# A change to a kernel

A Trainium2 kernel in raw Bass. Each change is traced through the code before it is run; then its result is given, and at the end why.

## The inputs

From the reference program:

~~~python
kernel_name = 'mk_seq_postln_d1_jaxref_r4_957358'
_drawn_inputs = setup_inputs
def setup_inputs(seed: int=0):
    np.random.seed(seed)
    _w = jnp.asarray
    def _L0_attn_setup():
        import jax, jax.numpy as jnp
        import numpy as np
        N_HEAD = 16
        def _rope_cos_sin(T, D):
            half = D // 2
            i = jnp.arange(half, dtype=jnp.float32)
            alpha = 1.0 / 10000.0 ** (2.0 * i / D)
            ang = jnp.arange(T, dtype=jnp.float32)[:, None] * alpha
            return (jnp.cos(ang), jnp.sin(ang))
        def _apply_rope(t, cos, sin):
            half = t.shape[-1] // 2
            xr, xi = (t[..., :half], t[..., half:])
            return jnp.concatenate([xr * cos - xi * sin, xr * sin + xi * cos], axis=-1)
        key = jax.random.key(seed)
        ks = jax.random.split(key, 5)
        B, T, C = (4, 512, 256)
        s = 0.02
        x = jax.random.normal(ks[0], (B, T, C), jnp.float32)
        wq = jax.random.normal(ks[1], (C, C), jnp.float32) * s
        wk = jax.random.normal(ks[2], (C, C), jnp.float32) * s
        wv = jax.random.normal(ks[3], (C, C), jnp.float32) * s
        wp = jax.random.normal(ks[4], (C, C), jnp.float32) * s
        zb = jnp.zeros((C,), jnp.float32)
        return {'x': x, 'wq': wq, 'bq': zb, 'wk': wk, 'bk': zb, 'wv': wv, 'bv': zb, 'wp': wp, 'bp': zb}
    _L0_attn_in = _L0_attn_setup()
    def _L0_ffn_setup():
        import jax, jax.numpy as jnp
        import numpy as np
        TOP_K = 8
        NUM_EXPERTS = 32
        HIDDEN = 256
        EXPERT_DIM = 128
        key = jax.random.key(seed)
        k1, k2, k3, k4 = jax.random.split(key, 4)
        hidden_states = jax.random.normal(k1, (1, 512, HIDDEN), dtype=jnp.float32)
        gate_w = jax.random.normal(k2, (NUM_EXPERTS, HIDDEN), dtype=jnp.float32) * 0.02
        gate_up_w = jax.random.normal(k3, (NUM_EXPERTS, 2 * EXPERT_DIM, HIDDEN), dtype=jnp.float32) * 0.02
        down_w = jax.random.normal(k4, (NUM_EXPERTS, HIDDEN, EXPERT_DIM), dtype=jnp.float32) * 0.02
        return {'hidden_states': hidden_states, 'gate_w': gate_w, 'gate_up_w': gate_up_w, 'down_w': down_w}
    _L0_ffn_in = _L0_ffn_setup()
    _d = {'L0_attn_x': _L0_attn_in['x'], 'L0_attn_wq': _L0_attn_in['wq'], 'L0_attn_bq': _L0_attn_in['bq'], 'L0_attn_wk': _L0_attn_in['wk'], 'L0_attn_bk': _L0_attn_in['bk'], 'L0_attn_wv': _L0_attn_in['wv'], 'L0_attn_bv': _L0_attn_in['bv'], 'L0_attn_wp': _L0_attn_in['wp'], 'L0_attn_bp': _L0_attn_in['bp'], 'L0_ffn_gate_w': _L0_ffn_in['gate_w'], 'L0_ffn_gate_up_w': _L0_ffn_in['gate_up_w'], 'L0_ffn_down_w': _L0_ffn_in['down_w']}
    _x0 = _d['L0_attn_x']
    _d['L0_attn_x'] = jax.random.normal(jax.random.fold_in(jax.random.key(seed), 1), (16, 512, 256), dtype=_x0.dtype)
    del _x0
    return _d
def setup_inputs(seed=0):
    import zlib
    import numpy as np
    out = dict(_drawn_inputs(seed))
    spreads = {'L0_attn_bq': (0.0, 0.8),
     'L0_attn_bk': (0.0, 0.8),
     'L0_attn_bv': (0.0, 0.1),
     'L0_attn_bp': (0.0, 0.1)}
    factors = {'L0_attn_wq': 8.0,
     'L0_attn_wk': 8.0,
     'L0_attn_wv': 4.666,
     'L0_ffn_gate_w': 8.0,
     'L0_ffn_gate_up_w': 8.0,
     'L0_ffn_down_w': 8.0}
    for name, (base, spread) in spreads.items():
        noise = np.random.default_rng([zlib.crc32(name.encode()), seed]).standard_normal(out[name].shape)
        drawn = base * np.exp(spread * noise) if base else spread * noise
        out[name] = jnp.asarray(drawn.astype(out[name].dtype))
    for name, factor in factors.items():
        out[name] = (out[name] * factor).astype(out[name].dtype)
    return out
~~~

## The kernel

This version passes the check below. Parts that the changes do not touch are left out, as marked.

~~~python
from contextlib import ExitStack
import numpy as np
import concourse.bass as bass
import concourse.mybir as mybir
F32 = mybir.dt.float32
BF16 = mybir.dt.bfloat16
F16 = mybir.dt.float16
I32 = mybir.dt.int32
ALU = mybir.AluOpType
ACT = mybir.ActivationFunctionType
AX = mybir.AxisListType
P = 128
B, T, C = 16, 512, 256
H, D = 16, 16
E, F, TOPK = 32, 128, 8
NT = T // P
NC = C // P
NQ = H // 4
# ... lines 19 to 21 left out
KS = 6 * D
KX = KS + 3
DV = D + 1
VW = NT * H * DV + D
MUNITS = [(3, h, 1) for h in range(4)] + [(2, h, 1) for h in range(4)] + [(1, 0, 2), (1, 2, 2), (0, 0, 4)]
# ... lines 27 to 34 stand in the diff
SLOT_REC_IN = 10
SLOT_NUM = 14
# ... lines 37 to 43 stand in the diff
SLOT_RANK = 28
SLOT_WEIGHTS = (29, 30)
SLOT_TABLE = 31
SLOT_TABLE_OUT = 1
# ... lines 48 to 56 stand in the diff
NG = len(GROUPS)
GMAX = max(hi - lo for lo, hi in GROUPS)
RS = [(hi - lo) * T + BLK for lo, hi in GROUPS]
NDUMMY = 32
NROW = [E * rs + NDUMMY * BLK for rs in RS]
MB = GMAX * T // BLK
# ... lines 63 to 71 left out
NACC = 4
NREG = 8
RT = 11
VT = 7
# ... lines 76 to 82 left out
    for (lo, hi), (first, last) in zip(GROUPS, COMBINE):
# ... lines 84 to 88 left out
GROUP_OF = [g for g in range(NG) for _ in range(NSLOT[g])]
def batch_group(b):
    return [g for g, (lo, hi) in enumerate(GROUPS) if lo <= b < hi][0]
def table_of(i):
    return [g for g, (lo, hi) in enumerate(GROUPS) if hi == i]
def y_bank(n):
# ... lines 95 to 100 stand in the diff
    n = NQ * i + e // LE
    if n < E:
        return 0, n
    return (1, n - E) if n - E < 22 else None
def odd_plan():
    bank, at = {}, [0]
    def take(i, *job):
        bank[job] = 6 if i >= B else 4 + at[0] % 3
        at[0] += 1
    for kc in range(NC):
        take(0, "x", 0, kc)
    for n in range(2):
        for half in range(2):
            take(0, "qk", 0, n, half)
# ... lines 115 to 122 stand in the diff
            end, nxt = 1 <= i <= B, i <= B - 2
            for place in range(3):
                if place == 0 and e == SLOT_TABLE_OUT and table_of(i - 1):
                    take(i, "table", i - 1)
                if place == 1:
# ... lines 128 to 135 left out
                    if e in SLOT_PROJECT and end:
                        take(i, "project", i - 1, SLOT_PROJECT.index(e))
                    if e in SLOT_X1 and end:
                        take(i, "x1", i - 1, SLOT_X1.index(e))
                    if e == SLOT_ROUTER and end:
# ... lines 141 to 152 stand in the diff
                    take(i, "gu", p + E * stage - 1)
                    take(i, "dn", p + E * stage - 1)
                if stage == 1 and p in (2, 3):
                    take(i, "fin", p - 2)
    return bank
ODD_BANK = odd_plan()
def odd_bank(*job):
    return ODD_BANK[job]
def build(nc, x, wq, bq, wk, bk, wv, bv, wp, bp, gate_w, gate_up_w, down_w,
          cos_t, sin_t, ident_h, mask_h, route_h, zeros_h, out, NB=B):
    parts_dram = nc.dram_tensor("qk_parts", [B, 2, H * KS, T], BF16, kind="Internal").ap()
    att_dram = nc.dram_tensor("attention", [B, H, 2, D, T], F32, kind="Internal").ap()
    x1_dram = nc.dram_tensor("x1_scratch", [B, T, C], F32, kind="Internal").ap()
    rec_dram = nc.dram_tensor("reciprocals", [B, H, T], F32, kind="Internal").ap()
    xsort = [nc.dram_tensor(f"x_sorted{k}", [NROW[k], 2 * C], F16, kind="Internal").ap() for k in range(NG)]
    ysort = [nc.dram_tensor(f"y_sorted{k}", [NROW[k], C], I32, kind="Internal").ap() for k in range(NG)]
    with ExitStack() as ctx:
        def sb(name, shape, dt=F32):
            return ctx.enter_context(nc.sbuf_tensor(name, shape, dt))
        def sem(name):
            return ctx.enter_context(nc.semaphore(name))
# ... lines 174 to 177 left out
        wkT = sb("wkT", [P, NC, C])
        wvT = sb("wvT", [P, NC, C])
        wpT = sb("wpT", [P, NC, C])
        gateT = sb("gateT", [P, NC, E])
        cosT = sb("cosT", [P, T])
# ... lines 183 to 190 stand in the diff
        maskq = sb("maskq", [P, P], BF16)
        maskk = sb("maskk", [P, P], BF16)
        before = sb("before", [P, P], BF16)
        ones = sb("ones", [P, P], BF16)
        mgh = sb("mgh", [P, E])
        tiny = sb("tiny", [P, 48])
# ... lines 197 to 202 stand in the diff
        jcol, m256 = [route[:, k:k + 1] for k in range(2)], route[:, 2 + NG * E:2 + NG * E + MB]
        base0 = [route[:, 2 + g * E:2 + (g + 1) * E] for g in range(NG)]
        qs = sb("qs", [P, 3, 4, T], BF16)
        ks = sb("ks", [P, 3, 4, T], BF16)
        vx = sb("vx", [P, 2 * VW])
# ... lines 208 to 211 left out
        ynum = sb("ynum", [P, NC, T])
        den = sb("den", [P, H * T // P])
        qf = sb("qf", [P, 2, T])
        pbuf = sb("pbuf", [P, 2, 3, T], BF16)
# ... lines 216 to 219 left out
        mrow = sb("mrow", [12, T], BF16)
        x1 = sb("x1", [P, NT, C])
# ... lines 222 to 225 left out
        mv = sb("mv", [P, NT, 2])
# ... lines 227 to 261 left out
        ps = ctx.enter_context(nc.psum_tensor("ps", [P, 8, 512], F32))
        BANK_G, BANK_U, BANK_ST, BANK_PV, BANK_X = (0, 1), (2, 3), 0, 7, (4, 5)
        s_cst = sem("s_cst")
        s_wnat = sem("s_wnat")
        s_row = [sem("s_row0"), sem("s_row1")]
        s_drow = [sem("s_drow0"), sem("s_drow1")]
        s_set = sem("s_set")
        s_wT = sem("s_wT"); s_wev = sem("s_wev")
        s_sv = sem("s_sv"); s_mid = sem("s_mid")
        s_scl = sem("s_scl"); s_str = sem("s_str"); s_shi = sem("s_shi"); s_slo = sem("s_slo")
        s_mm = sem("s_mm"); s_dtr = sem("s_dtr"); s_dev = sem("s_dev"); s_dm = sem("s_dm")
# ... lines 273 to 279 stand in the diff
        s_mt = sem("s_mt"); s_mr = sem("s_mr")
# ... lines 281 to 288 stand in the diff
        s_tcomp = sem("s_tcomp"); s_ttr = sem("s_ttr"); s_tab = sem("s_tab")
        s_hi = sem("s_hi"); s_lo = sem("s_lo")
        s_xs = [sem(f"s_xs{k}") for k in range(NXR)]
        s_xt = sem("s_xt"); s_xe = sem("s_xe")
        s_g = sem("s_g"); s_u = sem("s_u"); s_d = sem("s_d")
        s_th = sem("s_th"); s_t1 = sem("s_t1"); s_t2 = sem("s_t2"); s_hh = sem("s_hh"); s_h = sem("s_h")
        s_yc = [sem("s_yc0"), sem("s_yc1")]
        s_ys = [sem("s_ys0"), sem("s_ys1")]
        s_yg = [sem(f"s_yg{k}") for k in range(NYG)]
# ... lines 298 to 306 stand in the diff
                eng.wait_ge(s, value)
        def has(i, lo, hi):
            return lo <= i <= hi
# ... lines 310 to 326 left out
        def value_columns(r, t, h):
            at = r * VW + t * H * DV + h * DV
# ... lines 329 to 350 left out
        def _(sp):
            for dst, src in ((ident[:, :], ident_h), (cosT[:, :], cos_t), (sinT[:, :], sin_t)):
                sp.dma_start(dst, src).then_inc(s_cst, 16)
# ... lines 354 to 361 stand in the diff
            for n, src in enumerate((wq, wk)):
                for r in range(2):
                    sp.dma_start(x1T[:, n, r * C:(r + 1) * C],
                                 src.rearrange("(h r j) c -> r h j c", h=H, r=2)[r]).then_inc(s_wnat, 16)
# ... lines 366 to 396 left out
            def reciprocals_in(b):
# ... lines 398 to 401 left out
                for c in range(NC):
                    src = rec_dram[b][8 * c:8 * c + 8, :].rearrange("h (o t) -> h o t", o=1).to_broadcast([8, D, T])
# ... lines 404 to 409 left out
            def write_parts(b, n):
                runs = (((0, 3, 0), (3, 2, 0), (5, 1, 0)), ((0, 3, 0), (3, 2, 1), (5, 1, 2)))[n]
                wait(sp, s_pp, 2 * b + n + 1)
                dst = parts_dram[b, n].rearrange("(p r a) t -> r p a t", r=2, a=6)
                for half in range(2):
                    for at, count, part in runs:
                        src = pbuf[:, half, part:part + count, :] if n == 0 else \
                            pbuf[:, half, part:part + 1, :].to_broadcast([P, count, T])
                        sp.dma_start(dst[half][:, at:at + count, :], src).then_inc(s_qkw, 16)
# ... lines 419 to 429 left out
            def block_in(n):
# ... lines 431 to 439 left out
                src = xsort[g][bass.ds(x_row(n), BLK), :].rearrange("(p m) c -> p m c", m=2)
                sp.dma_start(xnat[:, n % NXR, :, :], src).then_inc(s_xs[n % NXR], 16)
            def block_out(n):
                wait(sp, s_yc[n % 2], n // 2 + 1)
                dst = ysort[GROUP_OF[n // 2]][bass.ds(y_row(n), BLK), :].rearrange("(p m) c -> p m c", m=2)
# ... lines 445 to 477 left out
            for i in range(NB):
                nxt = has(i, 0, NB - 2)
                for e in range(STEPS):
                    m, k = NQ * i + e // LE, e % LE
                    if k == 0 and m + 2 < NQ * NB:
# ... lines 483 to 490 stand in the diff
            for n in range(6):
                block_in(n)
# ... lines 493 to 513 left out
            rows_out(B * NT - 1)
            for r in range(NACC):
                sp.wait_ge(s_os[r], 16 * B * NT // NACC)
        @block.gpsimd
        def _(pool):
# ... lines 519 to 555 stand in the diff
                    wait(pool, s_idx, b + 1)
                    wait(pool, s_lo, b + 1)
                for k in range(TOPK):
                    at = idx[:, b, t * TOPK + k:t * TOPK + k + 1]
                    pool.indirect_dma_start(xsort[g][:, :], bass.IndirectOffsetOnAxis(ap=at, axis=0),
                                            xhl[:, t, :], None).then_inc(s_scat, 16)
            def gather(n):
# ... lines 563 to 570 left out
                at = idx[:, b, t * TOPK + k:t * TOPK + k + 1]
# ... lines 572 to 581 left out
            pool.wait_ge(s_set, N_SET)
            for i in range(NB + 2):
                for e in range(STEPS):
                    if e == 0 and i >= 2:
# ... lines 586 to 602 stand in the diff
            for n in range(B * NT * TOPK):
                gather(n)
                if n % TOPK == 6 and n >= 2 * TOPK - 2:
                    last_rsqrt(n // TOPK - 1)
            last_rsqrt(B * NT - 1)
        @block.tensor
        def _(pe):
            mmul = nc.tensor.matmul
            class Odd:
                last = {}
                def take(self, s, value, *job):
                    k = odd_bank(*job)
                    if k in self.last:
                        wait(pe, *self.last[k])
                    self.last[k] = (s, value)
                    return k
            odd = Odd()
# ... lines 620 to 625 left out
            pe.wait_ge(s_set, N_SET)
            for n, m in enumerate((0, 1)):
                xpose4(n, lambda k: x1T[:, m, (k % 2) * C + (k // 2) * P:(k % 2) * C + (k // 2) * P + P]).then_inc(s_wT, 1)
            for n, nat in enumerate((wv_nat, wp_nat)):
                xpose4(2 + n, lambda k: nat[:, k % 2, (k // 2) * P:(k // 2) * P + P]).then_inc(s_wT, 1)
            for n in range(2):
# ... lines 632 to 637 stand in the diff
                    pe.wait_ge(s_scl, 2 * n + 2)
                    k = odd.take(s_slo, n + 1, "gu", n)
                    xpose4(k, lambda j: rows_gu(n % 2)[:, j % 2, (j // 2) * P:(j // 2) * P + P]).then_inc(s_str, 1)
                    pe.wait_ge(s_drow[n % 2], 16 * (n // 2 + 1))
                    k = odd.take(s_dev, 2 * n + 2, "dn", n)
# ... lines 643 to 645 left out
                if stage == 1 and e in (2, 3):
# ... lines 647 to 652 left out
                    src = (mxd, rwide)[e - 2]
# ... lines 654 to 660 left out
            def p1_qk(b, n, half):
# ... lines 662 to 667 left out
                last.then_inc(s_p1q, 1)
            def p1_v(b, v):
                wait(pe, s_xT, 2 * b + 2)
                k = odd.take(s_vx, 2 * b + v + 1, "v", b, v)
                for m in range(2):
                    t = 2 * v + m
                    for kc in range(NC):
# ... lines 675 to 696 stand in the diff
                last.then_inc(s_mt, 1)
            def score(i, g, k, a):
                m = NQ * i + g
# ... lines 700 to 707 left out
            def pv(i, g, s):
                wait(pe, s_exp, 64 * i + 16 * g + 4 * s + 4)
                if g == 0 and s == 0:
                    wait(pe, s_vx, 2 * (i + 1))
                if s == 0:
                    wait(pe, s_yv, NQ * i + g)
                for j in range(4):
                    last = mmul(ps[32 * j:32 * j + 32, BANK_PV, s * P:T], value_columns(i % 2, s, 4 * g + j),
                                pT[s % 2][:, j, 0:T - s * P],
# ... lines 717 to 729 stand in the diff
                k = odd.take(s_x1T, 2 * b + kc + 1, "x1", b, kc)
                xpose4(k, lambda n: x1[:, n, kc * P:(kc + 1) * P]).then_inc(s_x1t, 1)
# ... lines 732 to 739 left out
            def rank(b):
# ... lines 741 to 743 left out
                for n in range(NT + 1):
                    src = mk[:, NT - n:2 * NT + 1 - n, :].rearrange("p t e -> p (t e)")
# ... lines 746 to 813 left out
            def odd_job(i, e, place):
                end, nxt = has(i, 1, NB), has(i, 0, NB - 2)
# ... lines 816 to 818 left out
                if place == 1:
# ... lines 820 to 827 left out
                    if e in SLOT_PROJECT and end:
                        project(i - 1, SLOT_PROJECT.index(e))
                    if e in SLOT_X1 and end:
                        x1_transpose(i - 1, SLOT_X1.index(e))
                    if e == SLOT_ROUTER and end:
# ... lines 833 to 845 stand in the diff
                for half in range(2):
                    p1_qk(0, n, half)
# ... lines 848 to 855 stand in the diff
                    score(i, g, k, 0)
# ... lines 857 to 885 left out
        def _(act):
            def actv(o, i, f, **k):
                return nc.scalar.activation(o, i, f, **k)
# ... lines 889 to 894 left out
            def scale_rows(stage, e):
                n = e + E * stage - 1
                if 0 <= n < E:
                    act.wait_ge(s_sv, 3 * n + 3)
                    for m in range(2):
                        actv(rows_gu(n % 2)[:, m, :], rows_gu(n % 2)[:, m, :], ACT.Copy,
                             scale=rcp[:, n % 2, m:m + 1]).then_inc(s_scl, 1)
# ... lines 902 to 927 left out
            def x1_out(b, kc):
# ... lines 929 to 932 left out
                wait(act, s_x1t, 2 * b + kc + 1)
                actv(x1T[:, kc, :], ps[:, odd_bank("x1", b, kc), :], ACT.Copy).then_inc(s_x1T, 1)
# ... lines 935 to 946 stand in the diff
                wait(act, s_st, 64 * i + 16 * g + 2 * k + a + 1)
                wait(act, s_pv, 4 * NQ * i + 4 * g + s - 1)
                actv(pT[s % 2][:, h, 0:n], ps[:, BANK_ST + h, 0:n], ACT.Exp,
                     scale=float(1.0 / np.sqrt(np.float32(D)))).then_inc(s_exp, 1)
            def upper_rows(b):
                wait(act, s_x1, NT * (b + 1))
# ... lines 953 to 970 left out
            def tanh(s):
                wait(act, s_g, s + 1)
                wait(act, s_h, s - 1)
                for a in range(2):
                    actv(hf[:, s % 2, a * BLK:(a + 1) * BLK], ps[:, BANK_G[s % 2], a * BLK:(a + 1) * BLK], ACT.Tanh,
                         scale=mgh[:, bass.ds(expert(2 * s + a), 1)]).then_inc(s_th, 1)
            def upper(s):
                wait(act, s_t2, s + 1)
                wait(act, s_d, 2 * (s - 1))
                actv(hh[:, s % 2, :], hf[:, s % 2, :], ACT.Copy).then_inc(s_hh, 1)
            def rows_copy(n):
# ... lines 982 to 984 left out
                wait(act, s_ys[n % 2], 16 * (n // 2))
# ... lines 986 to 992 stand in the diff
                    g, k = e // LE, e % LE
                    if k == 1 and (g > 0 or i > 0):
                        attention_out(*((i, g - 1) if g > 0 else (i - 1, NQ - 1)))
# ... lines 996 to 1001 left out
                    if e in SLOT_X and nxt:
# ... lines 1003 to 1010 stand in the diff
                        router_exp(i - 1)
            attention_out(NB - 1, NQ - 1)
            for n in range(2):
                block_copy(n)
            for k in range(S + LAG):
# ... lines 1016 to 1020 left out
                if k < S:
# ... lines 1022 to 1027 stand in the diff
                    block_copy(2 * k + 3)
                if k >= LAG:
# ... lines 1030 to 1035 left out
        def _(dve):
# ... lines 1037 to 1040 left out
            V.tensor_copy(maskq[:, :], x1[:, 0, 0:P]).then_inc(s_set, 1)
            V.tensor_copy(maskk[:, :], x1[:, 1, 0:P]).then_inc(s_set, 1)
            V.tensor_scalar(before[:, :], x1[:, 0, 0:P], 0.0, None, ALU.is_lt).then_inc(s_set, 1)
            V.memset(ones[:, :], 1.0).then_inc(s_set, 1)
            V.memset(ks[KS:KX, :, :, :], 1.0).then_inc(s_set, 1)
            V.memset(vx[:, :], 1.0).then_inc(s_set, 1)
            V.memset(mhalf[:, :], -0.5).then_inc(s_set, 1)
# ... lines 1048 to 1054 stand in the diff
                    dve.wait_ge(s_row[r], 16 * (e // 2 + 1))
                    V.tensor_reduce(mx2[:, r, :], rows_gu(r), axis=AX.X, op=ALU.max,
# ... lines 1057 to 1065 left out
            def prepare(stage, e):
# ... lines 1067 to 1095 left out
                if stage == 1 and 0 <= n < E // 2:
                    dve.wait_ge(s_dhi, n + 1)
                    V.tensor_tensor(dn[:, 2 * n:2 * n + 2, 1, :], scaled(n % 2), dn[:, 2 * n:2 * n + 2, 0, :],
                                    ALU.subtract).then_inc(s_dlo, 1)
            def rope(b, n, half):
                wait(dve, s_pp, 2 * b + n)
                if n == 0:
                    wait(dve, s_prj, 2 * (b - 2))
                bias = (bqc, bkc)[n]
                wait(dve, s_p1q, 4 * b + 2 * n + half + 1)
# ... lines 1106 to 1131 stand in the diff
                wait(dve, s_spl2, at + 2)
                V.tensor_copy(mp[:, :, 1, :], mr[:, :, :]).then_inc(s_spl2, 1)
                wait(dve, s_spl2, at + 3)
                V.tensor_tensor(mp[:, :, 2, :], mr[:, :, :], mp[:, :, 1, :], ALU.subtract).then_inc(s_spl, 1)
            def router_in(b):
                wait(dve, s_gt, b + 1)
                V.tensor_copy(lg[:, :, :], ps[:, odd_bank("router", b), 0:NT * E].rearrange("p (t e) -> p t e", t=NT)).then_inc(s_rt, 1)
            def router_choice(b, part):
                at = RT * b
# ... lines 1141 to 1148 left out
            def router_mask(b):
                at = RT * b
# ... lines 1151 to 1154 left out
            def rank_in(b):
                wait(dve, s_rank, b + 1)
                wait(dve, s_tcomp, TB[len([1 for lo, hi in GROUPS if hi <= b])])
                at = VT * b
# ... lines 1159 to 1169 left out
            def router_weights(b, part):
# ... lines 1171 to 1181 left out
                else:
# ... lines 1183 to 1185 left out
                    place = pos8[:, :, :].rearrange("p t (k o) -> p t k o", o=1).to_broadcast([P, NT, TOPK, E])
# ... lines 1187 to 1189 left out
            def block_table(g):
# ... lines 1191 to 1204 left out
                for k in range(5):
                    src, dst = cum[k % 2], cum[1 - k % 2]
# ... lines 1207 to 1221 left out
            def table_out(g):
                wait(dve, s_ttr, g + 1)
                V.tensor_copy(tab[:, 2 * SLOT0[g]:2 * SLOT0[g + 1]], ps[0:3, odd_bank("table", GROUPS[g][1]), 0:2 * NSLOT[g]]).then_inc(s_tab, 1)
# ... lines 1225 to 1231 stand in the diff
                tiles = range(2 * v, 2 * v + 2)
                wait(dve, s_ln1, LN * b + 2)
                for t in tiles:
                    V.bn_stats(st[:, t, :], x1[:, t, :]).then_inc(s_ln1, 1)
# ... lines 1236 to 1241 stand in the diff
            def gated(s):
                wait(dve, s_th, 2 * s + 2)
                V.scalar_tensor_tensor(out=hf[:, s % 2, :], in0=hf[:, s % 2, :], scalar=1.0, in1=ps[:, BANK_G[s % 2], :],
                                       op0=ALU.add, op1=ALU.mult).then_inc(s_t1, 1)
# ... lines 1246 to 1279 left out
            def last_stats(q):
                a, at = acc[:, q % NACC, :], 4 * q
# ... lines 1282 to 1300 left out
            def odd_job(i, e, place):
                end, nxt = has(i, 1, NB), has(i, 0, NB - 2)
# ... lines 1303 to 1305 left out
                if place == 1:
                    if e in SLOT_Q and nxt:
# ... lines 1308 to 1351 stand in the diff
                if e == SLOT_DIVIDE:
                    for c in range(NC):
# ... lines 1354 to 1359 stand in the diff
                    lower_rows(i - 1)
                    router_mask(i - 1)
                if e in SLOT_WEIGHTS:
                    router_weights(i - 1, SLOT_WEIGHTS.index(e))
                if e == SLOT_TABLE:
                    for t in table_of(i):
                        block_table(t)
            for i in range(NB):
# ... lines 1368 to 1373 stand in the diff
                        measure(*prep_step(i, e))
                    if e > 0 and prep_step(i, e - 1):
# ... lines 1376 to 1425 left out
~~~

## The check

Each version is built for the chip and then run in the instruction-level simulator with its race detector on. The run must end, and the outputs must be finite and agree with the reference within bounds. A version can fail by a data race, a semaphore race, a deadlock, NaN or inf, wrong values, a read of memory that it has not written, or a refusal by the build. The simulator fills memory that was never written with NaN and refuses most reads of bytes that still belong to an earlier tile. The race detector takes semaphore waits and drains, with what follows from them, as order. Queue order serves between TensorE's matmuls and transposes, except in the row-tile case below; on another engine it does not order a compute instruction's write after an earlier compute instruction's read, whatever the distance. It also counts as data races, when nothing orders them, two engines on one PSUM bank and 32-partition quadrant, reads included; two matmuls from different row tiles of one tiling mode into one bank and quadrant; and two Pool instructions in which different Q7 cores both read or both write the same 16 partitions, the cores being counted from each operand's start partition. A wait on an engine's compute instruction covers its earlier compute instructions. Most reads of SBUF or PSUM bytes last written under another tensor's name are refused, padding included.

## Change 1, to the kernel above

~~~diff
--- before.py
+++ after.py
@@ -27,8 +27,9 @@
 NM = len(MUNITS)
 SLOT_X = (0, 1)
 SLOT_Q = (2, 3)
-SLOT_K = (4, 5)
-SLOT_V = (6, 7)
+SLOT_V = (5, 6)
+SLOT_K = (7, 8)
+SLOT_PARTS = ((3, 4, 5, 6), (8, 9, 10, 12))
 SLOT_DEN = 4
 SLOT_RECIP = 6
 SLOT_REC_OUT = 7
@@ -37,7 +38,7 @@
 SLOT_DIVIDE = 17
 SLOT_PROJECT = (18, 19)
 SLOT_STATS = (19, 20)
-SLOT_NORM = 20
+SLOT_NORM = (20, 21, 22)
 SLOT_X1 = (24, 25)
 SLOT_SPLIT = 26
 SLOT_ROUTER = 26
@@ -48,9 +49,10 @@
 SLOT_TAILS = 3
 STEPS = 32
 LE = STEPS // NQ
-PLACES = [(0, 0), (0, 2), (1, 0), (1, 2), (2, 0), (2, 2), (3, 0), (3, 2), (4, 0), (4, 1), (4, 2)]
+PLACES = [(4, 0), (4, 2), (5, 0), (5, 2), (6, 0), (6, 2), (7, 0), (7, 2), (0, 0), (0, 2), (1, 0)]
 MSLOT = {at: m for m, at in enumerate(PLACES)}
-SPLIT, TURN, ROWS_K = (5, 0), (5, 2), 6
+MHALF = 4
+SPLIT, TURN, ROWS_K = (1, 2), (2, 2), 3
 PREP_K = 6
 BLK = 256
 GROUPS = ((0, 8), (8, 13), (13, 16))
@@ -95,6 +97,9 @@
     return (6, 7)[n % 2] if n // 2 >= TWO_Y else 7
 def y_on_vector(n):
     return n % 2 == 1 and n // 2 + LAG < COMBINE[0][0]
+def max_group(i, e):
+    n = NQ * i + e // LE + (2 if e % LE >= MHALF else 1)
+    return n if n < NQ * B else None
 def prep_step(i, e):
     if e % LE != PREP_K:
         return None
@@ -115,8 +120,11 @@
     for v in range(2):
         take(0, "v", 0, v)
     for m in range(NM):
-        take(0, "max", 0, 0, m)
-    take(0, "turn", 0, 0)
+        take(0, "max", 0, m)
+    take(0, "turn", 0)
+    for m, (k, place) in enumerate(PLACES):
+        if k >= MHALF:
+            take(0, "max", 1, m)
     for i in range(B + 2):
         for e in range(STEPS):
             g, k = e // LE, e % LE
@@ -141,12 +149,12 @@
                         take(i, "router", i - 1)
                 if place == 2 and e == SLOT_RANK and end:
                     take(i, "rank", i - 1)
-                if i < B if g < NQ - 1 else nxt:
-                    b, q = (i, g + 1) if g < NQ - 1 else (i + 1, 0)
+                n = max_group(i, e)
+                if n is not None:
                     if (k, place) in MSLOT:
-                        take(i, "max", b, q, MSLOT[k, place])
+                        take(i, "max", n, MSLOT[k, place])
                     if (k, place) == TURN:
-                        take(i, "turn", b, q)
+                        take(i, "turn", n)
             if prep_step(i, e):
                 stage, p = prep_step(i, e)
                 if p + E * stage in range(1, E + 1):
@@ -183,8 +191,8 @@
         sinT = sb("sinT", [P, T])
         bqc = sb("bqc", [P, 2])
         bkc = sb("bkc", [P, 2])
-        bv_b = sb("bv_b", [P, C])
-        bp_b = sb("bp_b", [P, C])
+        bvc = sb("bvc", [P, NC])
+        bias = sb("bias", [P, C])
         ident = sb("ident", [P, P])
         identb = sb("identb", [P, P], BF16)
         identh = sb("identh", [P, P], F16)
@@ -197,6 +205,7 @@
         tcol, st2 = [tiny[:, 0:6], tiny[:, 40:46]], tiny[:, 6:12]
         mv2, ve2, rs2 = tiny[:, 12:16].rearrange("p (r k) -> p r k", r=2), tiny[:, 16:18], tiny[:, 18:20]
         sm, ve, rs, rinv, rc = tiny[:, 20:24], tiny[:, 24:28], tiny[:, 28:32], tiny[:, 32:34], tiny[:, 34:36]
+        nb = tiny[:, 36:40]
         rcb = sb("rcb", [P, C])
         mhalf = sb("mhalf", [P, NT])
         route = sb("route", [P, 2 + NG * E + MB])
@@ -273,7 +282,7 @@
         s_fin = sem("s_fin"); s_rb = sem("s_rb"); s_rcb = sem("s_rcb")
         s_dsc = sem("s_dsc"); s_dhi = sem("s_dhi"); s_dlo = sem("s_dlo")
         s_xin = sem("s_xin"); s_p1t = sem("s_p1t"); s_xT = sem("s_xT")
-        s_p1q = sem("s_p1q"); s_rope = sem("s_rope"); s_pp = sem("s_pp"); s_pp2 = sem("s_pp2"); s_spl2 = sem("s_spl2"); s_qkw = sem("s_qkw")
+        s_p1q = sem("s_p1q"); s_rope = sem("s_rope"); s_pp = sem("s_pp"); s_rot = sem("s_rot"); s_part = sem("s_part"); s_rest = sem("s_rest"); s_spl2 = sem("s_spl2"); s_qkw = sem("s_qkw")
         s_p1v = sem("s_p1v"); s_vx = sem("s_vx")
         s_stk = [sem(f"s_stk{k}") for k in range(3)]
         s_mx = sem("s_mx"); s_red = sem("s_red"); s_spl = sem("s_spl")
@@ -281,8 +290,8 @@
         s_md = [sem(f"s_md{k}") for k in range(3)]
         s_st = sem("s_st"); s_exp = sem("s_exp"); s_pv = sem("s_pv"); s_yv = sem("s_yv")
         s_yw = sem("s_yw"); s_yd = sem("s_yd"); s_dn = sem("s_dn"); s_rw = sem("s_rw")
-        s_xr = sem("s_xr"); s_xb = sem("s_xb"); s_yn = sem("s_yn"); s_yr = sem("s_yr"); s_prj = sem("s_prj")
-        s_ln1 = sem("s_ln1"); s_rs1 = sem("s_rs1"); s_x1 = sem("s_x1"); s_x1s = sem("s_x1s")
+        s_xr = sem("s_xr"); s_yn = sem("s_yn"); s_yr = sem("s_yr"); s_prj = sem("s_prj")
+        s_ln1 = sem("s_ln1"); s_rs1 = sem("s_rs1"); s_nb = sem("s_nb"); s_bmm = sem("s_bmm"); s_bias = sem("s_bias"); s_x1 = sem("s_x1"); s_x1s = sem("s_x1s")
         s_x1t = sem("s_x1t"); s_x1T = sem("s_x1T"); s_gt = sem("s_gt"); s_ve = sem("s_ve")
         s_rt = sem("s_rt"); s_le = sem("s_le"); s_rank = sem("s_rank"); s_val = sem("s_val"); s_idx = sem("s_idx"); s_w8 = sem("s_w8")
         s_scat = sem("s_scat"); s_tail = sem("s_tail")
@@ -298,9 +307,9 @@
         s_x1r = [sem("s_x1r0"), sem("s_x1r1")]
         s_use = sem("s_use"); s_cmb = sem("s_cmb"); s_ve2 = sem("s_ve2"); s_rs2 = sem("s_rs2"); s_nrm = sem("s_nrm")
         s_os = [sem(f"s_os{k}") for k in range(NACC)]
-        N_CST = 16 * (3 + 4 + 2 + 2 + 1)
+        N_CST = 16 * (3 + 4 + 3 + 2 + 1)
         N_WNAT = 16 * (4 + 3)
-        N_SET = 12
+        N_SET = 14
         LN = 10
         def wait(eng, s, value):
             if value > 0:
@@ -354,8 +363,9 @@
             for dst, src in ((bqc, bq), (bkc, bk)):
                 for r in range(2):
                     sp.dma_start(dst[:, r:r + 1], src.rearrange("(h r j o) -> r h j o", h=H, r=2, o=1)[r]).then_inc(s_cst, 16)
-            for dst, src in ((bv_b, bv), (bp_b, bp)):
-                sp.dma_start(dst[:, :], src.rearrange("(o c) -> o c", o=1).to_broadcast([P, C])).then_inc(s_cst, 16)
+            for kc in range(NC):
+                sp.dma_start(bvc[:, kc:kc + 1], bv.rearrange("(n p o) -> n p o", p=P, o=1)[kc]).then_inc(s_cst, 16)
+            sp.dma_start(bias[:, :], bp.rearrange("(o c) -> o c", o=1).to_broadcast([P, C])).then_inc(s_cst, 16)
             sp.dma_start(x1[:, 0, 0:P], mask_h[0]).then_inc(s_cst, 16)
             sp.dma_start(x1[:, 1, 0:P], mask_h[1]).then_inc(s_cst, 16)
             sp.dma_start(route[:, :], route_h).then_inc(s_cst, 16)
@@ -483,8 +493,9 @@
                         load_stack(m + 2)
                     if k == ROWS_K and m + 1 < NQ * NB:
                         max_rows(m + 1)
-                    if e in (9, 13) and nxt:
-                        write_parts(i + 1, (9, 13).index(e))
+                    for n in range(2):
+                        if e == SLOT_PARTS[n][3] and nxt:
+                            write_parts(i + 1, n)
                     if i > 0:
                         end_of_batch(i, e)
                     tails(i, e)
@@ -519,37 +530,14 @@
             def load_x(b):
                 wait(pool, s_p1t, 2 * b)
                 pool.dma_start(xin[:, :, :], x[b].rearrange("(n p) c -> p n c", p=P)).then_inc(s_xin, 16)
-            def split_parts(b, n):
-                wait(pool, s_rope, 8 * b + 4 * n + 4)
-                nc.gpsimd.tensor_tensor(qf[:, 0, :], qf[:, 0, :], ynum[:, 0, :], ALU.subtract).then_inc(s_pp2, 1)
-                nc.gpsimd.tensor_tensor(qf[:, 1, :], qf[:, 1, :], ynum[:, 1, :], ALU.add).then_inc(s_pp2, 1)
-                wait(pool, s_pp2, 10 * b + 5 * n + 2)
-                wait(pool, s_qkw, 192 * b + 96 * n)
-                nc.gpsimd.tensor_scalar(pbuf[:, :, 0, :], qf[:, :, :], 1.0, 0.0, ALU.mult, ALU.add).then_inc(s_pp2, 1)
-                wait(pool, s_pp2, 10 * b + 5 * n + 3)
-                nc.gpsimd.tensor_tensor(qf[:, :, :], qf[:, :, :], pbuf[:, :, 0, :], ALU.subtract).then_inc(s_pp2, 1)
-                wait(pool, s_pp2, 10 * b + 5 * n + 4)
-                nc.gpsimd.tensor_scalar(pbuf[:, :, 1, :], qf[:, :, :], 1.0, 0.0, ALU.mult, ALU.add).then_inc(s_pp2, 1)
-                wait(pool, s_pp2, 10 * b + 5 * n + 5)
-                nc.gpsimd.tensor_tensor(pbuf[:, :, 2, :], qf[:, :, :], pbuf[:, :, 1, :], ALU.subtract).then_inc(s_pp, 1)
             def rsqrt(b):
                 wait(pool, s_ln1, LN * b + LN)
                 nc.gpsimd.tensor_scalar(ve[:, :], mv[:, :, 1], 1.0, EPS, ALU.mult, ALU.add).then_inc(s_ve, 1)
                 wait(pool, s_ve, b + 1)
                 nc.gpsimd.tensor_tensor(rs[:, :], ve[:, :], mhalf[:, :], ALU.pow).then_inc(s_rs1, 1)
-            def ln_norm(b):
-                wait(pool, s_rs1, b + 1)
-                for t in range(NT):
-                    nc.gpsimd.tensor_scalar(x1[:, t, :], x1[:, t, :], mv[:, t, 0:1], rs[:, t:t + 1],
-                                            ALU.subtract, ALU.mult).then_inc(s_x1, 1)
             def store_x1(b):
                 wait(pool, s_x1, NT * (b + 1))
                 pool.dma_start(x1_dram[b].rearrange("(n p) c -> p n c", p=P), x1[:, :, :]).then_inc(s_x1s, 16)
-            def residual(b):
-                wait(pool, s_xr, 16 * (b + 1))
-                nc.gpsimd.tensor_tensor(x1[:, :, :], x1[:, :, :],
-                                        bp_b[:, :].rearrange("p (o c) -> p o c", o=1).to_broadcast([P, NT, C]),
-                                        ALU.add).then_inc(s_xb, 1)
             def scatter(b, t):
                 g = batch_group(b)
                 if t == 0:
@@ -586,17 +574,11 @@
                         scatter(i - 2, 1)
                     if e == 2 and i + 2 < NB:
                         load_x(i + 2)
-                    if e == 4 and has(i, 0, NB - 2):
-                        split_parts(i + 1, 0)
-                    if e == 6 and has(i, 0, NB - 2):
-                        split_parts(i + 1, 1)
-                    if e == 13 and has(i, 1, NB):
-                        residual(i - 1)
-                    if e in (14, 17) and i >= 2:
-                        scatter(i - 2, (14, 17).index(e) + 2)
-                    if e == SLOT_NORM and has(i, 1, NB):
+                    if e in (5, 10) and i >= 2:
+                        scatter(i - 2, (5, 10).index(e) + 2)
+                    if e == SLOT_NORM[0] and has(i, 1, NB):
                         rsqrt(i - 1)
-                        ln_norm(i - 1)
+                    if e == SLOT_NORM[2] and has(i, 1, NB):
                         store_x1(i - 1)
                     if e == 29 and has(i, 1, NB):
                         scatter(i - 1, 0)
@@ -632,6 +614,9 @@
                 last = nc.tensor.transpose(ps[:, 4, n * E:(n + 1) * E], gate_nat[:, n * P:(n + 1) * P], ident[0:E, 0:E])
             last.then_inc(s_wT, 1)
             pe.wait_ge(s_wev, 5)
+            for kc in range(NC):
+                last = mmul(ps[:, BANK_PV, 0:C], x1[:, 2 + kc, 0:P], wpT[:, kc, :], start=(kc == 0), stop=(kc == NC - 1))
+            last.then_inc(s_bmm, 1)
             def prepare(stage, e):
                 n = e + E * stage - 1
                 if 0 <= n < E:
@@ -675,22 +660,21 @@
                         last = mmul(ps[:, k, m * C:(m + 1) * C], xTden[:, kc, t * P:(t + 1) * P], wvT[:, kc, :],
                                     start=(kc == 0), stop=(kc == NC - 1))
                 last.then_inc(s_p1v, 1)
-            def max_unit(b, g, m):
+            def max_unit(at, m):
                 tt, h0, nh = MUNITS[m]
-                at = NQ * b + g
                 r, n = at % 3, (tt + 1) * P
                 if m == 0:
                     wait(pe, s_stk[r], 32 * (at // 3 + 1))
-                k = odd.take(s_red, NM * NQ * b + NM * g + m + 1, "max", b, g, m)
+                k = odd.take(s_red, NM * at + m + 1, "max", at, m)
                 for a in range(nh):
                     h = h0 + a
                     mmul(ps[:, k, a * n:(a + 1) * n], qs[0:KS, r, h, tt * P:(tt + 1) * P], ks[0:KS, r, h, 0:n],
                          start=True, stop=False)
                     last = mmul(ps[:, k, a * n + tt * P:(a + 1) * n], identb[:, :], maskq[:, :], start=False, stop=True)
                 last.then_inc(s_mx, 1)
-            def max_transpose(b, g):
-                wait(pe, s_spl, 4 * b + g + 1)
-                k = odd.take(s_mr, 4 * b + g + 1, "turn", b, g)
+            def max_transpose(at):
+                wait(pe, s_spl, at + 1)
+                k = odd.take(s_mr, at + 1, "turn", at)
                 o = ps[:, k, :].bitcast(BF16)
                 for t in range(NT):
                     last = nc.tensor.transpose(o[0:12, t * P:(t + 1) * P], mp[:, t, :, :].rearrange("q a h -> q (a h)"), identb[:, :])
@@ -717,13 +701,15 @@
                                 start=(s == 0), stop=(s == NT - 1), tile_position=(0, 32 * j))
                 last.then_inc(s_pv, 1)
             def project(b, v):
+                wait(pe, s_bias, 1)
                 wait(pe, s_yn, 2 * b + 2)
                 k = odd.take(s_ln1, LN * b + v + 1, "project", b, v)
                 for m in range(2):
                     t = 2 * v + m
+                    mmul(ps[:, k, m * C:(m + 1) * C], ident[:, :], bias[:, :], start=True, stop=False)
                     for kc in range(NC):
                         last = mmul(ps[:, k, m * C:(m + 1) * C], ynum[:, kc, t * P:(t + 1) * P], wpT[:, kc, :],
-                                    start=(kc == 0), stop=(kc == NC - 1))
+                                    start=False, stop=(kc == NC - 1))
                 last.then_inc(s_prj, 1)
             def x1_transpose(b, kc):
                 wait(pe, s_x1, NT * (b + 1))
@@ -833,13 +819,12 @@
                         router(i - 1)
                 if place == 2 and e == SLOT_RANK and end:
                     rank(i - 1)
-                g, k = e // LE, e % LE
-                if has(i, 0, NB - 1) if g < NQ - 1 else nxt:
-                    b, q = (i, g + 1) if g < NQ - 1 else (i + 1, 0)
+                k, n = e % LE, max_group(i, e)
+                if n is not None:
                     if (k, place) in MSLOT:
-                        max_unit(b, q, MSLOT[k, place])
+                        max_unit(n, MSLOT[k, place])
                     if (k, place) == TURN:
-                        max_transpose(b, q)
+                        max_transpose(n)
             for kc in range(NC):
                 p1_transpose(0, kc)
             for n in range(2):
@@ -848,8 +833,11 @@
             for v in range(2):
                 p1_v(0, v)
             for m in range(NM):
-                max_unit(0, 0, m)
-            max_transpose(0, 0)
+                max_unit(0, m)
+            max_transpose(0)
+            for m, (k, place) in enumerate(PLACES):
+                if k >= MHALF:
+                    max_unit(1, m)
             for i in range(NB):
                 for e in range(STEPS):
                     g, k = e // LE, e % LE
@@ -935,12 +923,31 @@
             def router_exp(b):
                 wait(act, s_rt, RT * b + RT)
                 actv(le[:, :, :], lg[:, :, :], ACT.Exp).then_inc(s_le, 1)
-            def max_out(b, g):
-                wait(act, s_mt, 4 * b + g + 1)
-                m = NQ * b + g - 1
+            def max_out(at):
+                wait(act, s_mt, at + 1)
+                m = at - 1
                 if m >= 0:
                     wait(act, s_md[m % 3], 16 * (m // 3 + 1))
-                actv(mrow[:, :], ps[0:12, odd_bank("turn", b, g), :].bitcast(BF16)[:, 0:T], ACT.Copy).then_inc(s_mr, 1)
+                actv(mrow[:, :], ps[0:12, odd_bank("turn", at), :].bitcast(BF16)[:, 0:T], ACT.Copy).then_inc(s_mr, 1)
+            def part_copy(b, n, part):
+                at = 2 * b + n
+                if part == 0:
+                    wait(act, s_rot, 2 * at + 2)
+                    wait(act, s_qkw, 96 * at)
+                else:
+                    wait(act, s_rest, at + 1)
+                actv(pbuf[:, :, part, :], qf[:, :, :], ACT.Copy).then_inc(s_part, 1)
+            def values(b, v):
+                wait(act, s_pv, 4 * NQ * (b - 1))
+                wait(act, s_p1v, 2 * b + v + 1)
+                at = (b % 2) * VW + 2 * v * H * DV
+                dst = vx[:, at:at + 2 * H * DV].rearrange("p (m h d) -> p m h d", m=2, h=H)
+                actv(dst[:, :, :, 0:D], ps[:, odd_bank("v", b, v), :].rearrange("p (m h d) -> p m h d", m=2, h=H),
+                     ACT.Copy).then_inc(s_vx, 1)
+            def ln_norm(b):
+                wait(act, s_nb, b + 1)
+                for t in range(NT):
+                    actv(x1[:, t, :], x1[:, t, :], ACT.Identity, bias=nb[:, t:t + 1], scale=rs[:, t:t + 1]).then_inc(s_x1, 1)
             def exp(i, g, k, a):
                 s, h = k // 2, 2 * (k % 2) + a
                 n = T - s * P
@@ -986,7 +993,13 @@
                 actv(ysb[:, n % 2, :, :].rearrange("p m c -> p (m c)"), ps[:, y_bank(n), :], ACT.Copy).then_inc(s_yc[n % 2], 1)
             for kc in range(NC):
                 x_out(0, kc)
-            max_out(0, 0)
+            part_copy(0, 0, 0)
+            part_copy(0, 0, 1)
+            part_copy(0, 1, 0)
+            part_copy(0, 1, 1)
+            for v in range(2):
+                values(0, v)
+            max_out(0)
             for i in range(NB):
                 nxt, end = has(i, 0, NB - 2), has(i, 1, NB)
                 for e in range(STEPS):
@@ -1003,8 +1016,15 @@
                         x_out(i + 1, SLOT_X.index(e))
                     if e in SLOT_X1 and end:
                         x1_out(i - 1, SLOT_X1.index(e))
-                    if k == TURN[0] and (g < NQ - 1 or nxt):
-                        max_out(*((i, g + 1) if g < NQ - 1 else (i + 1, 0)))
+                    if e in SLOT_V and nxt:
+                        values(i + 1, SLOT_V.index(e))
+                    for n in range(2):
+                        if e in SLOT_PARTS[n][1:3] and nxt:
+                            part_copy(i + 1, n, SLOT_PARTS[n][1:3].index(e))
+                    if k == TURN[0] and max_group(i, e) is not None:
+                        max_out(max_group(i, e))
+                    if e == SLOT_NORM[2] and end:
+                        ln_norm(i - 1)
                     if e == SLOT_SPLIT and end:
                         upper_rows(i - 1)
                     if e == SLOT_RANK and end:
@@ -1022,6 +1042,8 @@
                     tanh(k)
                 if k >= LAG:
                     rows_copy(2 * (k - LAG))
+                if e == SLOT_NORM[2] and i == NB:
+                    ln_norm(i - 1)
                 if e in SLOT_X1 and i == NB:
                     x1_out(i - 1, SLOT_X1.index(e))
                 if k < S:
@@ -1048,7 +1070,11 @@
             V.memset(mk[:, 0:NT, :], 0.0).then_inc(s_set, 1)
             V.memset(mk[:, 2 * NT, :], 0.0).then_inc(s_set, 1)
             V.tensor_copy(base[:, :], base0[0]).then_inc(s_set, 1)
+            for kc in range(NC):
+                V.tensor_copy(x1[:, 2 + kc, 0:P], bvc[:, kc:kc + 1].to_broadcast([P, P])).then_inc(s_set, 1)
             dve.wait_ge(s_set, N_SET)
+            dve.wait_ge(s_bmm, 1)
+            V.tensor_tensor(bias[:, :], bias[:, :], ps[:, BANK_PV, 0:C], ALU.add).then_inc(s_bias, 1)
             def measure(stage, e):
                 if stage == 0:
                     r = e % 2
@@ -1106,26 +1132,31 @@
                 for dst, tab_ in ((qf[:, half, :], cosT), (ynum[:, 1 - half, :], sinT)):
                     V.scalar_tensor_tensor(out=dst, in0=ps[:, odd_bank("qk", b, n, half), :], scalar=bias[:, half:half + 1], in1=tab_[:, :],
                                            op0=ALU.add, op1=ALU.mult).then_inc(s_rope, 1)
-            def values(b, v):
-                wait(dve, s_pv, 4 * NQ * (b - 1))
-                wait(dve, s_p1v, 2 * b + v + 1)
-                at = (b % 2) * VW + 2 * v * H * DV
-                dst = vx[:, at:at + 2 * H * DV].rearrange("p (m h d) -> p m h d", m=2, h=H)
-                V.tensor_tensor(dst[:, :, :, 0:D],
-                                ps[:, odd_bank("v", b, v), :].rearrange("p (m h d) -> p m h d", m=2, h=H),
-                                bv_b[:, :].rearrange("p (o h d) -> p o h d", o=1, h=H).to_broadcast([P, 2, H, D]),
-                                ALU.add).then_inc(s_vx, 1)
-            def reduce_unit(b, g, m):
+            def rotate(b, n):
+                wait(dve, s_rope, 8 * b + 4 * n + 4)
+                V.tensor_tensor(qf[:, 0, :], qf[:, 0, :], ynum[:, 0, :], ALU.subtract).then_inc(s_rot, 1)
+                V.tensor_tensor(qf[:, 1, :], qf[:, 1, :], ynum[:, 1, :], ALU.add).then_inc(s_rot, 1)
+            def rest(b, n):
+                at = 2 * b + n
+                wait(dve, s_rot, 2 * at + 2)
+                wait(dve, s_part, 2 * at + 1)
+                V.tensor_tensor(qf[:, :, :], qf[:, :, :], pbuf[:, :, 0, :], ALU.subtract).then_inc(s_rest, 1)
+            def last_part(b, n):
+                at = 2 * b + n
+                wait(dve, s_rest, at + 1)
+                wait(dve, s_part, 2 * at + 2)
+                V.tensor_tensor(pbuf[:, :, 2, :], qf[:, :, :], pbuf[:, :, 1, :], ALU.subtract).then_inc(s_pp, 1)
+            def reduce_unit(at, m):
                 tt, h0, nh = MUNITS[m]
                 n = (tt + 1) * P
-                wait(dve, s_mx, NM * NQ * b + NM * g + m + 1)
+                wait(dve, s_mx, NM * at + m + 1)
                 V.tensor_reduce(mn[:, tt, h0:h0 + nh],
-                                ps[:, odd_bank("max", b, g, m), 0:nh * n].rearrange("p (a n) -> p a n", a=nh),
+                                ps[:, odd_bank("max", at, m), 0:nh * n].rearrange("p (a n) -> p a n", a=nh),
                                 axis=AX.X, op=ALU.max, negate=True).then_inc(s_red, 1)
-            def split_max(b, g):
-                wait(dve, s_red, NM * NQ * b + NM * g + NM)
-                wait(dve, s_mt, 4 * b + g)
-                at = 12 * b + 3 * g
+            def split_max(m):
+                wait(dve, s_red, NM * m + NM)
+                wait(dve, s_mt, m)
+                at = 3 * m
                 V.tensor_copy(mp[:, :, 0, :], mn[:, :, :]).then_inc(s_spl2, 1)
                 wait(dve, s_spl2, at + 1)
                 V.tensor_tensor(mr[:, :, :], mn[:, :, :], mp[:, :, 0, :], ALU.subtract).then_inc(s_spl2, 1)
@@ -1225,7 +1256,7 @@
             def ln_add(b, v):
                 wait(dve, s_prj, 2 * b + v + 1)
                 if v == 0:
-                    wait(dve, s_xb, b + 1)
+                    wait(dve, s_xr, 16 * (b + 1))
                 part = x1[:, 2 * v:2 * v + 2, :].rearrange("p n c -> p (n c)")
                 V.tensor_tensor(part, part, ps[:, odd_bank("project", b, v), :], ALU.add).then_inc(s_ln1, 1)
             def ln_stats(b, v):
@@ -1236,6 +1267,11 @@
                 wait(dve, s_ln1, LN * b + 4 * v + 4)
                 for t in tiles:
                     V.bn_aggr(mv[:, t, :], st[:, t, :]).then_inc(s_ln1, 1)
+            def mean_column(b):
+                wait(dve, s_rs1, b + 1)
+                wait(dve, s_x1, NT * b)
+                V.scalar_tensor_tensor(out=nb[:, :], in0=mv[:, :, 0], scalar=-1.0, in1=rs[:, :],
+                                       op0=ALU.mult, op1=ALU.mult).then_inc(s_nb, 1)
             def lower_rows(b):
                 wait(dve, s_hi, b + 1)
                 V.tensor_tensor(xhl[:, :, C:2 * C], x1[:, :, :], xhl[:, :, 0:C], ALU.subtract).then_inc(s_lo, 1)
@@ -1308,44 +1344,30 @@
                         rope(i + 1, 0, SLOT_Q.index(e))
                     if e in SLOT_K and nxt:
                         rope(i + 1, 1, SLOT_K.index(e))
-                    if e in SLOT_V and nxt:
-                        values(i + 1, SLOT_V.index(e))
                     if e in SLOT_PROJECT and end:
                         ln_add(i - 1, SLOT_PROJECT.index(e))
                     if e == SLOT_ROUTER and end:
                         router_in(i - 1)
                 if place == 2 and e == SLOT_RANK and end:
                     rank_in(i - 1)
-                g, k = e // LE, e % LE
-                if has(i, 0, NB - 1) if g < NQ - 1 else has(i, 0, NB - 2):
-                    b, q = (i, g + 1) if g < NQ - 1 else (i + 1, 0)
+                k, n = e % LE, max_group(i, e)
+                if n is not None:
                     if (k, place) in MSLOT:
-                        reduce_unit(b, q, MSLOT[k, place])
+                        reduce_unit(n, MSLOT[k, place])
                     if (k, place) == SPLIT:
-                        split_max(b, q)
-            def split_first(n):
-                dve.wait_ge(s_rope, 4 * n + 4)
-                V.tensor_tensor(qf[:, 0, :], qf[:, 0, :], ynum[:, 0, :], ALU.subtract).then_inc(s_pp2, 1)
-                V.tensor_tensor(qf[:, 1, :], qf[:, 1, :], ynum[:, 1, :], ALU.add).then_inc(s_pp2, 1)
-                if n == 1:
-                    dve.wait_ge(s_qkw, 96)
-                for part in range(2):
-                    dve.wait_ge(s_pp2, 5 * n + 2 + 2 * part)
-                    V.tensor_copy(pbuf[:, :, part, :], qf[:, :, :]).then_inc(s_pp2, 1)
-                    dve.wait_ge(s_pp2, 5 * n + 3 + 2 * part)
-                    if part == 0:
-                        V.tensor_tensor(qf[:, :, :], qf[:, :, :], pbuf[:, :, 0, :], ALU.subtract).then_inc(s_pp2, 1)
-                    else:
-                        V.tensor_tensor(pbuf[:, :, 2, :], qf[:, :, :], pbuf[:, :, 1, :], ALU.subtract).then_inc(s_pp, 1)
+                        split_max(n)
             for n in range(2):
                 for half in range(2):
                     rope(0, n, half)
-                split_first(n)
-            for v in range(2):
-                values(0, v)
+                rotate(0, n)
+                rest(0, n)
+                last_part(0, n)
             for m in range(NM):
-                reduce_unit(0, 0, m)
-            split_max(0, 0)
+                reduce_unit(0, m)
+            split_max(0)
+            for m, (k, place) in enumerate(PLACES):
+                if k >= MHALF:
+                    reduce_unit(1, m)
             def end_of_batch(i, e):
                 if e == SLOT_RECIP:
                     reciprocals(i - 1)
@@ -1354,6 +1376,8 @@
                         divide(i - 1, c)
                 if e in SLOT_STATS:
                     ln_stats(i - 1, SLOT_STATS.index(e))
+                if e == SLOT_NORM[1]:
+                    mean_column(i - 1)
                 if e in (SLOT_ROUTER, SLOT_ROUTER + 1):
                     router_choice(i - 1, e - SLOT_ROUTER)
                 if e == SLOT_ROUTER + 1:
@@ -1368,6 +1392,14 @@
                 for e in range(STEPS):
                     for place in range(3):
                         odd_job(i, e, place)
+                    for n in range(2):
+                        if i < NB - 1:
+                            if e == SLOT_PARTS[n][0]:
+                                rotate(i + 1, n)
+                            if e == SLOT_PARTS[n][1]:
+                                rest(i + 1, n)
+                            if e == SLOT_PARTS[n][2]:
+                                last_part(i + 1, n)
                     if i > 0:
                         end_of_batch(i, e)
                     if prep_step(i, e):
~~~

### Trace

1. The hunks in diff order.
- Slot constants: V moves to 5,6 and K to 7,8. SLOT_PARTS is added, SLOT_NORM becomes three slots, and PLACES, SPLIT, TURN and ROWS_K move.
- `max_group` and `odd_plan`: the maximum units run half a group further ahead.
- Buffers: `bv_b` and `bp_b` give way to `bvc` and `bias`, and `nb` is added in `tiny`.
- Semaphores: `s_pp2` and `s_xb` go; `s_rot`, `s_part`, `s_rest`, `s_nb`, `s_bmm` and `s_bias` come. N_CST and N_SET change.
- SP: new bias loads and `write_parts` slots.
- Pool: split, norm and residual are removed, and scatters 2 and 3 come earlier.
- PE: a setup matmul into bank 7, reindexed max units, and a bias matmul in `project`.
- ACT: `part_copy`, `values` and `ln_norm`.
- DVE: `x1` seeds, a bias add, `rotate`/`rest`/`last_part` and `mean_column`.

2. Setup counts. `bvc` takes two DMAs and `bias` one, so the group of 2 becomes 3, as in N_CST. DVE adds two `s_set` increments, so 12 becomes 14. `bvc` [128,2] is filled by rows kc*128+p. `tiny[:, 36:40]` lies between `rc` (34:36) and `tcol` (40:46), so nothing printed overlaps it. Memory shrinks, since two [P,256] tensors become [P,2] and [P,256]. Semaphores grow by four.

3. Bias algebra. `x1[:, 2+kc, 0:P]` holds bv[c] in every column. The bmm therefore gives sum_c bv[c]*wpT[c,:] on all 128 partitions, and DVE adds it to the broadcast bp. Softmax rows sum to one, so moving bv past attention is exact apart from rounding. In `project`, `ident.T @ bias` with start=True opens each half. The m=1 start clears the bits of the whole bank, but the m=0 half is already finished, and clearing bits leaves data (the Trainium skill, PSUM page). Values hold.

4. Can setup hang? DVE waits `s_bmm`, and PE issues bmm after `s_wev` 5. The printed DVE code between the `s_set` wait and the ropes has no `s_wev` increment, and PE's transposes run after `s_set`. The evacuations are in left-out lines, and nothing printed puts them behind DVE's new wait. Whether `wv_nat` or `wp_nat` lies in `x1[:, 2:4]` is also left out, so no fault is shown.

5. Does bank 7 collide between DVE's bias read and the first `pv`? `s_spl` 1 follows the bias add on DVE. PE waits for it in `max_transpose(0)`, before any `pv`. The read is ordered. `x1` seeds are read by bmm, then `s_bmm`, `s_bias` and later DVE signals lead to SP's later `write_parts` waits.

6. Rotary split, b=0 n=0 (at=0): ropes bring `s_rope` to 4, and `rotate` brings `s_rot` to 2. ACT part 0 waits for 2 and gives `s_part` 1; `rest` waits for that, then overwrites `qf`. ACT part 1 waits `s_rest` 1 and gives `s_part` 2; `last_part` gives `s_pp` 1. For n=1, at=1: `s_rope` 8, `s_rot` 4, `s_qkw` 96, `s_part` 3, `s_rest` 2, `s_part` 4, `s_pp` 2. For b=15 n=1, at=31: `s_rot` 64, `s_qkw` 2976 = 31*96, `s_part` 63 and 64. The next rope waits `s_pp`, which covers every `qf` reader, ACT included through `s_part`, and `rotate`'s reads of `ynum`. `pbuf` part 2 inherits the `s_qkw` wait through `s_part`. Closed.

7. Does the DVE/ACT ping-pong deadlock? At slot 4 DVE does its odd jobs, then `rest` waits for ACT's slot-4 copy. Beside counts from earlier slots such as `s_qkw` and `s_pv`, ACT needs only slot-4 scores and `s_rot` from slot 3. At slot 5 ACT does `values`, which needs PE's slot-5 V product, then part 1 needs `s_rest`. PE's bank waits in slot 5 look to DVE odd jobs issued before `last_part`. K follows at 8, 9 and 10, with SP at 12. No cycle appears. In the prologue ACT's copies precede `values`, and PE's later max units wait for both; DVE's matching order is the same.

8. Max pipeline. Prologue: group 0 whole, then group 1 m=0..7. Loop i=0: k<4 gives group 1 m=8,9,10; k>=4 gives group 2 m=0..7. `s_mx` and `s_red` therefore stay in order: 11, 19, 22, 30. A middle trip, i=7 g=2: k<4 group 31, k>=4 group 32, whose stack is loaded at e=16 after `write_parts` at 6 and 12. Last: group 63 begins at i=15 g=1 k=4 and ends at g=2; later values are 64 or more, giving None. The odd plan uses the same function.

9. Does `reduce_unit` of the next group overwrite `mn` during `split_max`? The second read of `mn` increments `s_spl2`, and DVE waits at+2 before going on. `split_max` waits `s_red` 11*m+11, which includes the early half. `mp` is guarded by `s_mt` m. `mrow` keeps its `s_md` wait. Rows at k=3 follow the turn at k=2, and the maximum units read only rows 0:96, so those row writes do not meet them.

10. `values` on ACT: `s_pv` 16*(b-1) guards the ring half, and `s_p1v` guards the bank; the initial memset is ordered through PE's `s_set` wait. ACT may read PSUM and write fp32 SBUF. The untouched ones column keeps 1.0.

11. Layer norm: ACT computes rs*x + nb with nb = -mean*rs. `s_nb` b+1 follows `s_rs1`, which follows `s_ln1` 10(b+1), so stats reads of `x1` are over. The next `nb` write waits `s_x1` 4b. Pool's next `rs` write follows `store_x1`, which waited `s_x1`, and `mv` is covered the same way. `ln_add` now waits `s_xr` 16(b+1) directly. The tail has `ln_norm` before `x1_out`, so batch 15 is included.

12. V now precedes K. Both read `xTden`, which `reciprocals_in` reuses at slot 10. If its left-out wait named only `s_p1v`, K's reads at 7 and 8 would be unguarded; `write_parts(…, 1)` at 12 comes too late to help. Lines 398 to 401 are left out, so this stays open and cannot carry a verdict. `SLOT_NUM` 14, which by its name refills `ynum`, still follows SP's `s_pp` wait, now at 12.

13. Weighing: no printed line yields a certain fault. A race on `xTden` is the largest residual risk, then a setup alias in `x1`. The riskiest printed access is `rest` overwriting `qf` while ACT copies it, closed by `wait(dve, s_part, 2 * at + 1)`. The forecast is a pass.

Verdict before the run: it passes the check (chance of passing: 78 in 100).

### Result

The version deadlocked.

~~~text
DeadlockException: Deadlock detected!
simulate(): machine quiescent with 15 timeline(s) still parked — deadlock:
  Core 0: PE waits for DVE, DVE waits for PE.
  Core 0: PE is stuck at I-12027 (Matmult, kernel.py:671): s_slo (Sem114) is 0 and must be >= 1. DVE I-55947 (TensorTensor, kernel.py:1096) would add 1, but comes 1 instruction after I-55945, where DVE is stuck; 31 more instructions would add to it.
  Core 0: DVE is stuck at I-55945 (TensorReduce, kernel.py:1153): s_mx (Sem141) is 40 and must be >= 41. PE I-12028 (Matmult, kernel.py:673) would add 1, but comes 1 instruction after I
~~~

## Trying a fix

PE holds at `max_unit`'s first matmul for `s_slo` 1, the release of the bank of "gu" 0. DVE holds in `reduce_unit` for `s_mx` 41, which the same unit gives; the message is cut after that. The counts run 19, 22, 30, 33, 41, so the unit is m=7 of group 3, at (7, 2), step 15. `odd_plan` takes "gu" 0 and "dn" 0 at the end of step 14. With three banks, m=6 takes the third and m=7 meets "gu". DVE prepares expert 0 only after its step-15 odd jobs. The new PLACES fill k=7 while `PREP_K` stays 6. At step 7 of later batches, the K job likely meets it too. The slot after preparation may hold at most one odd job; only k=2 gives that, and mends every place at once.

~~~diff
--- before.py
+++ after.py
@@ -54,5 +54,5 @@
 MHALF = 4
 SPLIT, TURN, ROWS_K = (1, 2), (2, 2), 3
-PREP_K = 6
+PREP_K = 2
 BLK = 256
 GROUPS = ((0, 8), (8, 13), (13, 16))
~~~

After the turn at (2, 2) come "gu" and "dn"; slot 3 then has no maximum unit and at most one Q or project job, on the third bank, which waits for ACT's `max_out`. Units at k=4 reach the weight banks after DVE's slot-3 preparation. The plan follows `prep_step`, so banks agree, and no count or space changes. Risks are a left-out line tied to the old slot and a race on `xTden` hidden so far. A pass is more likely than not. Chance of passing: 70 in 100.

The patched version passed the check.

The run confirms the cure: the wait cycle is gone and no other fault appeared, though the patched version was not run on a chip. The patch adds no wait and keeps the change; it moves weight preparation to k=2, so that DVE's part of it falls in slot k=3, which holds neither a maximum unit nor the turn, and gives up only the old place of that work. The try's "likely" about the K job rests on left-out lines, and no run tested that place alone. The forecast's risk on `xTden` brought no report.

## Why change 1 failed

A take on a rotating bank waits for the last user's release. If DVE gives that release later in its own order than the job that needs the bank, neither engine can go on. This follows from `self.last` and DVE's program order. Before the change, `PLACES` put no maximum unit at k=7. A chip would hang too: the Trainium skill (TensorE page) makes VectorE strict FIFO and keeps MATMULs in program order, so neither wait can be met (not run).

The trace in hindsight. Step 7 went wrong, and step 8 is true but stopped short. Step 7 looked at the DVE/ACT exchange, and of PE's bank waits in the loop only at those of slot 5, then concluded "No cycle appears". The weight preparation's banks were never traced. Step 8 closed with "The odd plan uses the same function"; agreement on bank numbers says nothing about when a bank is freed. Step 13 inherited the gap: its "no printed line yields a certain fault" rested on that false conclusion, and it named a race on `xTden` as the largest residual risk and forecast a pass without weighing a deadlock over the banks.

Four printed facts point to it (that DVE's preparation gives `s_slo` stands in left-out lines, and the message bears it out): `take(i, "gu", ...)` and `take(i, "dn", ...)` at the end of the slot, the modulus of three, two places with k=7 in the new `PLACES`, and DVE's `prep_step(i, e - 1)` after `odd_job`.

The counts in steps 2, 6 and 8 hold. Step 12's `xTden` suspicion is not borne out: the patched version keeps that order and no race was reported, which settles only the simulator.

To carry over. When jobs move onto slots of a rotating bank pool, count the takes between each take and its release in the releasing engine's order. If the count wraps the pool before that release, check whether the releasing engine must first consume the wrapped job.
